# A change to a kernel

A Trainium2 kernel in Tile for eight cores. Each change is traced through the code before it is run; then its result is given, and at the end why.

## The inputs

From the reference program:

~~~python
kernel_name = 'mk_prb_d2_jaxref_r8_db9777'
~~~

The reference program's inputs, by name, type and shape, before any split over the cores:

~~~text
L0_attn_x: bfloat16 [8, 512, 128]
L0_attn_W1q: bfloat16 [128, 128]
L0_attn_b1q: bfloat16 [128]
L0_attn_W2q: bfloat16 [128, 128]
L0_attn_b2q: bfloat16 [128]
L0_attn_W1k: bfloat16 [128, 128]
L0_attn_b1k: bfloat16 [128]
L0_attn_W2k: bfloat16 [128, 128]
L0_attn_b2k: bfloat16 [128]
L0_attn_W1v: bfloat16 [128, 128]
L0_attn_b1v: bfloat16 [128]
L0_attn_W2v: bfloat16 [128, 128]
L0_attn_b2v: bfloat16 [128]
L0_attn_ln_w: bfloat16 [128]
L0_attn_ln_b: bfloat16 [128]
L0_ffn_w_gate: bfloat16 [352, 128]
L0_ffn_w_up: bfloat16 [352, 128]
L0_ffn_w_down: bfloat16 [128, 352]
L1_attn_Wq: bfloat16 [128, 1024]
L1_attn_bq: bfloat16 [1024]
L1_attn_Wk: bfloat16 [128, 64]
L1_attn_bk: bfloat16 [64]
L1_attn_Wv: bfloat16 [128, 64]
L1_attn_bv: bfloat16 [64]
L1_attn_Wo: bfloat16 [1024, 128]
L1_attn_bo: bfloat16 [128]
L1_ffn_Wg: bfloat16 [128, 8]
L1_ffn_bg: bfloat16 [8]
L1_ffn_W1: bfloat16 [8, 128, 512]
L1_ffn_b1: bfloat16 [8, 512]
L1_ffn_W2: bfloat16 [8, 512, 128]
L1_ffn_b2: bfloat16 [8, 128]
~~~

## The kernel

This version passes the check below. Lines that stand in the diff are not repeated here, as marked.

~~~python
from concourse import mybir
import concourse.bass as bass
dt = mybir.dt
F32 = dt.float32
BF = dt.bfloat16
# ... lines 6 to 11 stand in the diff
    every = ("core_a", "core_b", "hbm")
    return {
        "L0_attn_x": (every, None, None),
        "L0_ffn_w_gate": (every, None),
        "L0_ffn_w_up": (every, None),
        "L0_ffn_w_down": (every, None),
    }
def tok4(ap, b):
# ... lines 20 to 49 stand in the diff
    ve = pool.tile([128, n], F32, name="ve", tag=tag + "ve")
    rs = pool.tile([128, n], F32, name="rs", tag=tag + "rs")
    nm = pool.tile([128, n], F32, name="nm", tag=tag + "nm")
    for k in range(n):
        nc.vector.bn_stats(st[:, k, :], src(k))
        nc.vector.bn_aggr(mv[:, k, :], st[:, k, :])
    nc.vector.tensor_scalar(ve[:], mv[:, :, 1], eps, None, A.add)
    nc.gpsimd.tensor_tensor(rs[:], ve[:], mhalf[:, 0:n], A.pow)
    return mv, rs, nm
def neg_mean(nc, mv, rs, nm):
    nc.vector.scalar_tensor_tensor(nm[:], mv[:, :, 0], -1.0, rs[:], A.mult, A.mult)
def kernel(tc, ins, outs):
    nc = tc.nc
# ... lines 63 to 71 stand in the diff
        nc.sync.dma_start(out=x_sb[:], in_=ins["L0_attn_x"][0].rearrange("(b p) c -> p b c", p=128))
        wraw = wp.tile([88, 192], BF, name="wraw")
        nc.scalar.dma_start(out=wraw[0:44, 0:128], in_=ins["L0_ffn_w_gate"][:, :])
        nc.scalar.dma_start(out=wraw[44:88, 0:128], in_=ins["L0_ffn_w_up"][:, :])
        nc.scalar.dma_start(out=wraw[:, 128:192], in_=ins["L0_ffn_w_down"][:, :].flatten().rearrange("(p e) -> p e", e=64))
        w0 = {}
        for nm in ["W1q", "W1k", "W1v", "W2q", "W2k", "W2v"]:
            w0[nm] = wp.tile([128, 128], BF, name=nm)
        for nm in ["W1q", "W1k", "W1v"]:
            nc.sync.dma_start(out=w0[nm][:], in_=ins["L0_attn_" + nm][:, :])
        rows = wp.tile([16, 128], BF, name="rows")
        for i, nm in enumerate(["b1q", "b1k", "b1v", "b2q", "b2k"]):
            nc.sync.dma_start(out=rows[i:i + 1, :], in_=ins["L0_attn_" + nm][:].unsqueeze(0))
        for nm in ["W2q", "W2k", "W2v"]:
            nc.sync.dma_start(out=w0[nm][:], in_=ins["L0_attn_" + nm][:, :])
        nc.sync.dma_start(out=rows[5:13, :], in_=ins["L1_attn_bq"][:].rearrange("(j f) -> j f", f=128))
        nc.sync.dma_start(out=rows[13:14, 0:64], in_=ins["L1_attn_bk"][:].unsqueeze(0))
        nc.sync.dma_start(out=rows[13:14, 64:128], in_=ins["L1_attn_bk"][:].unsqueeze(0))
        NR = 14
        b2v_r = wp.tile([1, 128], BF, name="b2v_r")
        nc.sync.dma_start(out=b2v_r[:], in_=ins["L0_attn_b2v"][:].unsqueeze(0))
        lnw = wp.tile([128, 128], BF, name="lnw")
        nc.sync.dma_start(out=lnw[:], in_=ins["L0_attn_ln_w"][:].unsqueeze(0).to_broadcast([128, 128]))
        lnb = wp.tile([1, 128], BF, name="lnb")
        nc.sync.dma_start(out=lnb[:], in_=ins["L0_attn_ln_b"][:].unsqueeze(0))
        wk2 = wp.tile([128, 128], BF, name="wk2")
        nc.sync.dma_start(out=wk2[:, 0:64], in_=ins["L1_attn_Wk"][:, :])
        nc.sync.dma_start(out=wk2[:, 64:128], in_=ins["L1_attn_Wk"][:, :])
        wq = wp.tile([128, 1024], BF, name="wq")
        nc.sync.dma_start(out=wq[:], in_=ins["L1_attn_Wq"][:, :])
        wv = wp.tile([128, 64], BF, name="wv")
        nc.sync.dma_start(out=wv[:], in_=ins["L1_attn_Wv"][:, :])
        bv_r = wp.tile([1, 64], BF, name="bv_r")
        nc.sync.dma_start(out=bv_r[:], in_=ins["L1_attn_bv"][:].unsqueeze(0))
        wgt = wp.tile([128, 8], BF, name="wgt")
        nc.sync.dma_start(out=wgt[:], in_=ins["L1_ffn_Wg"][:, :])
        bg_r = wp.tile([1, 8], BF, name="bg_r")
        nc.sync.dma_start(out=bg_r[:], in_=ins["L1_ffn_bg"][:].unsqueeze(0))
        b2o = wp.tile([8, 128], BF, name="b2o")
        nc.sync.dma_start(out=b2o[:], in_=ins["L1_ffn_b2"][:, :])
        bo_r = wp.tile([1, 128], BF, name="bo_r")
        nc.sync.dma_start(out=bo_r[:], in_=ins["L1_attn_bo"][:].unsqueeze(0))
        b1r = wp.tile([8, 512], BF, name="b1r")
        nc.sync.dma_start(out=b1r[:], in_=ins["L1_ffn_b1"][:, :])
        mhalf = wp.tile([128, 4], F32, name="mhalf")
        V.memset(mhalf[:], -0.5)
        ones1 = wp.tile([1, 128], BF, name="ones1")
        V.memset(ones1[:], 1.0)
        onesc = wp.tile([128, 1], BF, name="onesc")
        V.memset(onesc[:], 1.0)
        cmean = wp.tile([128, 128], BF, name="cmean")
        V.memset(cmean[:], -0.125 / 256.0)
# ... lines 124 to 129 stand in the diff
        G.memset(ident[:], 0.0)
        G.affine_select(out=ident[:], in_=ident[:], compare_op=A.not_equal, fill=1.0, base=0, pattern=[[-1, 128]], channel_multiplier=1)
        identf = wp.tile([128, 128], F32, name="identf")
# ... lines 133 to 159 stand in the diff
            s1, s2 = cc.sems
            i1 = cc.remote_dma_broadcast_einops(gu_all[:], gu_my[:], remote_sem=s1, repeat="R p f -> S p R f")
# ... lines 162 to 169 stand in the diff
        for t in (wo[0:1, 0, 0:1], w1[0:1, 0, 0:1], w2[0:1, 0, 0, 0:1]):
            G.tensor_copy(t, gu_all[0:1, 0, 0:1])
# ... lines 172 to 192 stand in the diff
            ps = bank("qk0_ps")
            T.matmul(ps[:], lhsT=w0["W2" + n][:], rhs=hT[n][:], start=True, stop=True)
            qk0[n] = sb.tile([128, 512], BF, name="qk0" + n)
            S.activation(qk0[n][:], ps[:], AF.Identity, bias=cols[:, 3 + i:4 + i])
        qT0, kT0 = qk0["q"], qk0["k"]
        vps = bank("v0_ps")
        for b in range(4):
            T.matmul(vps[:, b * 128:(b + 1) * 128], lhsT=hT["v"][:, b * 128:(b + 1) * 128], rhs=w0["W2v"][:], start=True, stop=False)
# ... lines 201 to 216 stand in the diff
            n = 512 - 128 * jb
            T.matmul(ps[:, 0:n], lhsT=kT0[:, jb * 128:(jb + 1) * 128], rhs=qT0[:, jb * 128:512], start=True, stop=True)
# ... lines 219 to 298 stand in the diff
        rsum = sb.tile([128, 16, 4], F32, name="rsum")
        att = sb.tile([128, 4, 128], F32, name="att")
        pts = {}
        def qproj(j):
# ... lines 303 to 448 stand in the diff
                    hp = slice(hh * 64, hh * 64 + 64)
                    for ib in range(4):
                        c = slice(ib * 128, (ib + 1) * 128)
                        ps = two("s2_ps")
                        T.matmul(ps[:, 0, :], lhsT=qT[hp, j, c], rhs=kT[hp, :], start=True, stop=True)
                        mx = wk.tile([128, 1], F32, name="mx")
                        V.tensor_reduce(mx[:], ps[:, 0, :], X, A.max)
                        V.tensor_scalar(mx[:], mx[:], -0.125, None, A.mult)
                        p2 = wk.tile([128, 512], BF, name="p2")
                        S.activation(p2[:], ps[:, 0, :], AF.Exp, bias=mx[:], scale=0.125)
                        tp = bank("p2T_ps", BF)
                        for t in range(4):
                            T.transpose(tp[:, t * 128:(t + 1) * 128], p2[:, t * 128:(t + 1) * 128], ident[:])
                        p2T = wk.tile([128, 512], BF, name="p2T")
                        V.tensor_copy(p2T[:], tp[:, 0:512])
                        o2 = bank("o2_ps")
                        for t in range(4):
                            T.matmul(o2[:, 0:65], lhsT=p2T[:, t * 128:(t + 1) * 128], rhs=v_aug[:, t, :], start=(t == 0), stop=(t == 3))
# ... lines 467 to 487 stand in the diff
            cc.remote_dma_broadcast_einops(every[:], res[:].rearrange("p a b -> p (a b)"), remote_sem=recv, repeat="R p f -> S p R f")
            cc.wait_inc(recv, 16, acquire=[every[:]])
        nc.sync.dma_start(out=out[:, :, :].rearrange("r (p b) c -> p r b c", b=4), in_=every[:].rearrange("p r (b c) -> p r b c", c=128))
~~~

## The check

Each version is built for the chip and then run in the instruction-level simulator with its race detector on. The run must end, and the outputs must be finite and agree with the reference within bounds. A version can fail by a data race, a semaphore race, a deadlock, NaN or inf, wrong values, a read of memory that it has not written, or a refusal by the build. The simulator fills memory that was never written with NaN and refuses most reads of bytes that still belong to an earlier tile. Tile gives a tile its slot at its first write; tiles of one tag take their slots in the order in which the code first writes them, while other ready work may be reordered; a deadlock over slots is found when the kernel is built.

## Change 1, to the kernel above

~~~diff
--- before.py
+++ after.py
@@ -6,6 +6,7 @@
 A = mybir.AluOpType
 AF = mybir.ActivationFunctionType
 X = mybir.AxisListType.X
+ET = mybir.EngineType
 FR = dt.float32r
 SIXTH = (1.0 + 2.0**-17) / 6.0
 def input_shard_spec():
@@ -20,30 +21,45 @@
     return ap.rearrange("p (a b) -> p a b", b=4)[:, :, b]
 def bc(ap, n):
     return ap.unsqueeze(len(ap.shape)).to_broadcast(list(ap.shape) + [n])
-def fp4_scale(nc, pool, src, nb, tag, parts=128):
+def fp4_steps(nc, pool, src, nb, tag, scaled, parts=128):
+    n = nb * 16
+    p = slice(0, parts)
+    V = nc.vector
     amax = pool.tile([128, nb], F32, name="q_amax", tag=tag + "a")
     sc = pool.tile([128, nb], F32, name="q_sc", tag=tag + "s")
     inv = pool.tile([128, nb], F32, name="q_inv", tag=tag + "i")
-    p = slice(0, parts)
-    nc.vector.tensor_reduce(amax[p, :], src.rearrange("p (a b) -> p a b", b=16), X, A.max, apply_absolute_value=True)
-    nc.vector.tensor_scalar(sc[p, :], amax[p, :], SIXTH, 1e-12, A.mult, A.max)
-    nc.vector.reciprocal(inv[p, :], sc[p, :])
-    return sc, inv
-def fp4_round(nc, pool, src, inv, nb, tag, parts=128):
-    n = nb * 16
-    p = slice(0, parts)
-    blk = lambda t: t.rearrange("p (a b) -> p a b", b=16)
-    V = nc.vector
     xn = pool.tile([128, n], F32, name="q_xn", tag=tag + "x")
+    ex = pool.tile([128, n], dt.int32, name="q_ex", tag=tag + "b")
     c = pool.tile([128, n], BF, name="q_c", tag=tag + "c")
     t = pool.tile([128, n], BF, name="q_t", tag=tag + "t")
+    V.tensor_reduce(amax[p, :], blk(src), X, A.max, apply_absolute_value=True)
+    yield
+    V.tensor_scalar(sc[p, :], amax[p, :], SIXTH, 1e-12, A.mult, A.max)
+    yield
+    V.reciprocal(inv[p, :], sc[p, :])
+    yield
     V.tensor_tensor(blk(xn[p, :]), blk(src), bc(inv[p, :], 16), A.mult)
-    ex = pool.tile([128, n], dt.int32, name="q_ex", tag=tag + "b")
+    yield
     V.tensor_scalar(ex[p, :], xn[p, :].bitcast(dt.int32), 0x7F800000, None, A.bitwise_and)
+    yield
     V.tensor_scalar(c[p, :], ex[p, :].bitcast(F32), 1.0, 96.0, A.max, A.mult)
+    yield
     V.tensor_tensor(t[p, :], xn[p, :], c[p, :], A.add)
+    yield
     V.tensor_tensor(t[p, :], t[p, :], c[p, :], A.subtract)
-    return t
+    yield
+    for eng, dst, c0, w in scaled:
+        eng.tensor_tensor(blk(dst), blk(t[p, c0:c0 + w]), bc(sc[p, c0 // 16:(c0 + w) // 16], 16), A.mult)
+        yield
+def blk(ap):
+    return ap.rearrange("p (a b) -> p a b", b=16)
+def run(*gens, n=None):
+    gens = list(gens)
+    while gens and n != 0:
+        for g in list(gens):
+            if next(g, gens) is gens:
+                gens.remove(g)
+        n = None if n is None else n - 1
 def ln_stats(nc, pool, src, eps, mhalf, tag, n=1):
     st = pool.tile([128, n, 6], F32, name="st", tag=tag + "st")
     mv = pool.tile([128, n, 2], F32, name="mv", tag=tag + "mv")
@@ -63,9 +79,10 @@
     V, S, G, T = nc.vector, nc.scalar, nc.gpsimd, nc.tensor
     out = outs[0]
     with tc.sbuf_pool(name="w", bufs=1) as wp, tc.sbuf_pool(name="sb", bufs=1) as sb, \
-            tc.sbuf_pool(name="wk", bufs=2) as wk, tc.psum_pool(name="ps", bufs=1) as pp:
+            tc.sbuf_pool(name="wk", bufs=2) as wk, tc.psum_pool(name="ps", bufs=1) as pp, \
+            tc.manual_schedule(engines={ET.PE, ET.Activation, ET.DVE, ET.Pool}):
         def bank(name, dtype=F32):
-            return pp.tile([128, 512 if dtype == F32 else 1024], dtype, name=name, tag="b", bufs=4)
+            return pp.tile([128, 512 if dtype == F32 else 1024], dtype, name=name, tag="b", bufs=3)
         def two(name):
             return pp.tile([128, 2, 512], F32, name=name, tag="S", bufs=2)
         x_sb = wp.tile([128, 4, 128], BF, name="x_sb")
@@ -124,6 +141,11 @@
         v_aug = sb.tile([128, 4, 65], BF, name="v_aug")
         V.memset(v_aug[:], 1.0)
         g9 = sb.tile([128, 4, 8], BF, name="g9")
+        hq = [sb.tile([128, 384], BF, name="hq%d" % b) for b in range(4)]
+        for b in range(4):
+            V.memset(hq[b][:, 352:384], 0.0)
+        wdq = sb.tile([128, 384], BF, name="wdq")
+        V.memset(wdq[:, 352:384], 0.0)
         dummy = wp.tile([1, 4], F32, name="dummy")
         S.activation(dummy[:, 0:1], mhalf[0:1, 0:1], AF.Gelu)
         ident = wp.tile([128, 128], BF, name="ident")
@@ -133,27 +155,32 @@
         G.tensor_copy(identf[:], ident[:])
         identr = wp.tile([128, 128], FR, name="identr")
         G.tensor_copy(identr[:], ident[:])
+        lower = wp.tile([128, 8, 8], BF, name="lower")
+        G.memset(lower[:], 1.0)
+        G.affine_select(out=lower[:], in_=lower[:], compare_op=A.is_gt, fill=0.0, base=0, pattern=[[1, 8], [-1, 8]], channel_multiplier=0)
         maskT = wp.tile([128, 128], BF, name="maskT")
         G.memset(maskT[:], 1.0)
         G.affine_select(out=maskT[:], in_=maskT[:], compare_op=A.is_ge, fill=0.0, base=0, pattern=[[1, 128]], channel_multiplier=-1)
-        blk = lambda t: t.rearrange("p (a b) -> p a b", b=16)
         xn = sb.tile([128, 4, 128], F32, name="xn")
         xnb = sb.tile([128, 4, 128], BF, name="xnb")
         mv, rs, nm = ln_stats(nc, sb, lambda b: x_sb[:, b, :], 1e-5, mhalf, "l0", 4)
+        wgu = sb.tile([88, 128], F32, name="wgu")
+        wdn = sb.tile([88, 64], BF, name="wdn")
+        wq4 = fp4_steps(nc, sb, wraw[:], 12, "qw", [(V, wgu[:], 0, 128), (V, wdn[:], 128, 64)], parts=88)
+        run(wq4, n=6)
         neg_mean(nc, mv, rs, nm)
         for b in range(4):
             S.activation(xnb[:, b, :], x_sb[:, b, :], AF.Identity, bias=nm[:, b:b + 1], scale=rs[:, b:b + 1])
             V.tensor_scalar(xn[:, b, :], x_sb[:, b, :], mv[:, b, 0:1], rs[:, b:b + 1], A.subtract, A.mult)
-        wsc, winv = fp4_scale(nc, sb, wraw[:], 12, "qw", parts=88)
-        wt = fp4_round(nc, sb, wraw[:], winv, 12, "qw", parts=88)
-        wgu = sb.tile([88, 128], F32, name="wgu")
-        V.tensor_tensor(blk(wgu[:]), blk(wt[0:88, 0:128]), bc(wsc[0:88, 0:8], 16), A.mult)
-        wdn = sb.tile([88, 64], BF, name="wdn")
-        V.tensor_tensor(blk(wdn[:]), blk(wt[0:88, 128:192]), bc(wsc[0:88, 8:12], 16), A.mult)
+            run(wq4, n=1)
+        rps = bank("rps", BF)
+        T.transpose(rps[:, 0:NR], rows[0:NR, :], ident[0:NR, 0:NR])
+        cols = wp.tile([128, NR], F32, name="cols")
         ps = bank("wgu_ps")
         T.transpose(ps[:, 0:88], wgu[:], identf[0:88, 0:88])
         gu_my = sb.tile([128, 88], FR, name="gu_my")
         S.copy(gu_my[:], ps[:, 0:88])
+        S.copy(cols[:], rps[:, 0:NR])
         gu_all = sb.tile([128, 8, 88], FR, name="gu_all")
         wd_all = nc.dram_tensor("wd_all", [8, 88, 64], BF, kind="Internal")
         with tc.collective(replica_groups=[list(range(8))], shared_outs=[gu_all[:], wd_all[:, :, :]], sems=2) as cc:
@@ -162,8 +189,7 @@
             i2 = cc.remote_dma_broadcast_einops(wd_all[:, :, :], wdn[:], remote_sem=s2, repeat="R p f -> S R p f")
             cc.wait_inc(s1, i1, acquire=[gu_all[:]])
             cc.wait_inc(s2, i2, acquire=[wd_all[:, :, :]])
-        wdq = sb.tile([128, 352], BF, name="wdq")
-        nc.sync.dma_start(out=wdq[:], in_=wd_all[:, :, :].rearrange("r p f -> (r p f)").rearrange("(a n) -> a n", n=352))
+        nc.sync.dma_start(out=wdq[:, 0:352], in_=wd_all[:, :, :].rearrange("r p f -> (r p f)").rearrange("(a n) -> a n", n=352))
         wo = wp.tile([128, 8, 128], BF, name="wo")
         w1 = wp.tile([128, 8, 512], BF, name="w1")
         w2 = wp.tile([128, 8, 4, 128], BF, name="w2")
@@ -172,21 +198,21 @@
         nc.sync.dma_start(out=wo[:], in_=ins["L1_attn_Wo"][:, :].rearrange("(j p) f -> p j f", p=128))
         nc.sync.dma_start(out=w1[:], in_=ins["L1_ffn_W1"][:, :, :].rearrange("e f h -> f e h"))
         nc.sync.dma_start(out=w2[:], in_=ins["L1_ffn_W2"][:, :, :].rearrange("e (p c) f -> p e c f", c=4))
-        rps = bank("rps", BF)
-        T.transpose(rps[:, 0:NR], rows[0:NR, :], ident[0:NR, 0:NR])
-        cols = wp.tile([128, NR], F32, name="cols")
-        S.copy(cols[:], rps[:, 0:NR])
+        xq = sb.tile([128, 4, 128], F32, name="xq")
+        half = lambda t, g: t[:, 2 * g:2 * g + 2, :].rearrange("p a b -> p (a b)")
+        run(*[fp4_steps(nc, sb, half(xn, g), 16, "qx%d" % g, [(V, half(xq, g), 0, 256)]) for g in range(2)])
         ps = bank("xnT_ps", BF)
         for b in range(4):
             T.transpose(ps[:, b * 128:(b + 1) * 128], xnb[:, b, :], ident[:])
         xnT = sb.tile([128, 512], BF, name="xnT")
         S.copy(xnT[:], ps[:, 0:512])
-        hT = {}
+        hT, hps = {}, {}
         for i, n in enumerate("qkv"):
-            ps = bank("h_ps")
-            T.matmul(ps[:], lhsT=w0["W1" + n][:], rhs=xnT[:], start=True, stop=True)
+            hps[n] = bank("h_ps")
+            T.matmul(hps[n][:], lhsT=w0["W1" + n][:], rhs=xnT[:], start=True, stop=True)
+        for i, n in enumerate("qkv"):
             hT[n] = sb.tile([128, 512], BF, name="h" + n)
-            S.activation(hT[n][:], ps[:], AF.Gelu, bias=cols[:, i:i + 1])
+            S.activation(hT[n][:], hps[n][:], AF.Gelu, bias=cols[:, i:i + 1])
         S.activation(dummy[:, 1:2], hT["v"][0:1, 0:1], AF.Silu)
         qk0 = {}
         for i, n in enumerate("qk"):
@@ -201,16 +227,19 @@
             T.matmul(vps[:, b * 128:(b + 1) * 128], lhsT=ones1[:], rhs=b2v_r[:], start=False, stop=True)
         v0 = sb.tile([128, 4, 128], BF, name="v0")
         S.copy(v0[:].rearrange("p a b -> p (a b)"), vps[:])
-        xq = sb.tile([128, 4, 128], F32, name="xq")
-        xf = xn[:].rearrange("p a b -> p (a b)")
-        xsc, xinv = fp4_scale(nc, sb, xf, 32, "qx")
-        xt = fp4_round(nc, sb, xf, xinv, 32, "qx")
-        V.tensor_tensor(blk(xq[:].rearrange("p a b -> p (a b)")), blk(xt[:]), bc(xsc[:], 16), A.mult)
+        xqT = sb.tile([128, 512], FR, name="xqT")
         ps = bank("xqT_ps")
         for b in range(4):
             T.transpose(ps[:, b * 128:(b + 1) * 128], xq[:, b, :], identf[:])
-        xqT = sb.tile([128, 512], FR, name="xqT")
         S.copy(xqT[:], ps[:])
+        gus, sgs = {}, {}
+        def gate_up(b):
+            gus[b] = two("gu")
+            T.matmul(gus[b][:, 0, 0:352], lhsT=xqT[:, b * 128:(b + 1) * 128], rhs=gu_all[:, :, 0:44], start=True, stop=True)
+            T.matmul(gus[b][:, 1, 0:352], lhsT=xqT[:, b * 128:(b + 1) * 128], rhs=gu_all[:, :, 44:88], start=True, stop=True)
+        def silu(b):
+            sgs[b] = wk.tile([128, 352], F32, name="sg")
+            S.activation(sgs[b][:], gus[b][:, 0, 0:352], AF.Silu)
         sT = sb.tile([128, 4, 512], BF, name="sT")
         for jb in range(4):
             ps = bank("s0_ps")
@@ -219,80 +248,100 @@
             V.tensor_tensor(sT[:, jb, jb * 128:(jb + 1) * 128], ps[:, 0:128], maskT[:], A.mult)
             if n > 128:
                 S.copy(sT[:, jb, (jb + 1) * 128:512], ps[:, 128:n])
+        gate_up(0)
+        gate_up(1)
+        silu(0)
+        silu(1)
         o0 = bank("o0_ps")
         on = sb.tile([128, 4, 128], F32, name="on")
         for ib in range(4):
             for jb in range(ib + 1):
                 T.matmul(o0[:, ib * 128:(ib + 1) * 128], lhsT=sT[:, jb, ib * 128:(ib + 1) * 128], rhs=v0[:, jb, :], start=(jb == 0), stop=(jb == ib))
         mv, rs, nm = ln_stats(nc, sb, lambda b: o0[:, b * 128:(b + 1) * 128], 1e-5 * 128 * 256, mhalf, "l0o", 4)
-        neg_mean(nc, mv, rs, nm)
-        for ib in range(4):
-            S.activation(on[:, ib, :], o0[:, ib * 128:(ib + 1) * 128], AF.Identity, bias=nm[:, ib:ib + 1], scale=rs[:, ib:ib + 1])
-        G.tensor_tensor(on[:], on[:], lnw[:].unsqueeze(1).to_broadcast([128, 4, 128]), A.mult)
-        hq = {}
-        for b in range(4):
-            gu = two("gu")
-            T.matmul(gu[:, 0, 0:352], lhsT=xqT[:, b * 128:(b + 1) * 128], rhs=gu_all[:, :, 0:44], start=True, stop=True)
-            T.matmul(gu[:, 1, 0:352], lhsT=xqT[:, b * 128:(b + 1) * 128], rhs=gu_all[:, :, 44:88], start=True, stop=True)
-            sg = wk.tile([128, 352], F32, name="sg")
-            S.activation(sg[:], gu[:, 0, 0:352], AF.Silu)
-            h = wk.tile([128, 352], F32, name="h")
-            V.tensor_tensor(h[:], sg[:], gu[:, 1, 0:352], A.mult)
-            hsc, hinv = fp4_scale(nc, wk, h[:], 22, "qh")
-            ht = fp4_round(nc, wk, h[:], hinv, 22, "qh")
-            hq[b] = wk.tile([128, 352], BF, name="hq", bufs=4)
-            G.tensor_tensor(blk(hq[b][:]), blk(ht[:]), bc(hsc[:], 16), A.mult)
         ps = bank("wdT_ps", BF)
         wdT = sb.tile([128, 3, 128], BF, name="wdT")
-        for a, n in ((0, 128), (1, 128), (2, 96)):
-            T.transpose(ps[0:n, a * 128:(a + 1) * 128], wdq[:, a * 128:a * 128 + n], ident[:])
-        S.copy(wdT[:, 0:2, :].rearrange("p a b -> p (a b)"), ps[:, 0:256])
-        S.copy(wdT[0:96, 2, :], ps[0:96, 256:384])
-        S.activation(dummy[:, 2:3], sg[0:1, 0:1], AF.Exp)
-        hqT = sb.tile([128, 3, 512], BF, name="hqT")
+        for a in range(3):
+            T.transpose(ps[:, a * 128:(a + 1) * 128], wdq[:, a * 128:(a + 1) * 128], ident[:])
+        wdT_ps = ps
         x1 = sb.tile([128, 4, 128], F32, name="x1")
         xn2 = sb.tile([128, 4, 128], BF, name="xn2")
         xT = sb.tile([128, 512], BF, name="xT")
         kT = sb.tile([128, 512], BF, name="kT")
         qT = sb.tile([128, 8, 512], BF, name="qT")
         nb = sb.tile([128, 1], F32, name="nb")
-        for b in range(4):
-            c = slice(b * 128, (b + 1) * 128)
+        hqT = [sb.tile([128, 3, 128], BF, name="hqT%d" % b) for b in range(4)]
+        def hquant(b, last):
+            h = wk.tile([128, 352], F32, name="h")
+            V.tensor_tensor(h[:], sgs[b][:], gus[b][:, 1, 0:352], A.mult)
+            yield
+            yield from fp4_steps(nc, wk, h[:], 22, "qh", [(last, hq[b][:, 0:352], 0, 352)])
+        dps = {}
+        def down0(b):
             ps = bank("hT_ps", BF)
-            for a, n in ((0, 128), (1, 128), (2, 96)):
-                T.transpose(ps[0:n, a * 128:(a + 1) * 128], hq[b][:, a * 128:a * 128 + n], ident[:])
-            S.copy(hqT[:, 0:2, c], ps[:, 0:256].rearrange("p (a b) -> p a b", b=128))
-            S.copy(hqT[0:96, 2, c], ps[0:96, 256:384])
-            dps = bank("d_ps")
-            T.matmul(dps[:, 0:128], lhsT=ident[:], rhs=x_sb[:, b, :], start=True, stop=False)
-            T.matmul(dps[:, 0:128], lhsT=ones1[:], rhs=lnb[:], start=False, stop=False)
-            for a, n in ((0, 128), (1, 128), (2, 96)):
-                T.matmul(dps[:, 0:128], lhsT=hqT[0:n, a, c], rhs=wdT[0:n, a, :], start=False, stop=(a == 2))
-            V.tensor_tensor(x1[:, b, :], dps[:, 0:128], on[:, b, :], A.add)
-            mv, rs, nm = ln_stats(nc, wk, lambda k: x1[:, b, :], 1e-5, mhalf, "l1")
-            V.tensor_scalar(xn2[:, b, :], x1[:, b, :], mv[:, 0, 0:1], rs[:], A.subtract, A.mult)
+            for a in range(3):
+                T.transpose(ps[:, a * 128:(a + 1) * 128], hq[b][:, a * 128:(a + 1) * 128], ident[:])
+            S.copy(hqT[b][:].rearrange("p a b -> p (a b)"), ps[:, 0:384])
+            dps[b] = bank("d_ps")
+            T.matmul(dps[b][:, 0:128], lhsT=ident[:], rhs=x_sb[:, b, :], start=True, stop=False)
+            T.matmul(dps[b][:, 0:128], lhsT=ones1[:], rhs=lnb[:], start=False, stop=False)
+            for a in range(3):
+                T.matmul(dps[b][:, 0:128], lhsT=hqT[b][:, a, :], rhs=wdT[:, a, :], start=False, stop=(a == 2))
+        lns = {}
+        def norm1(g):
+            for b in (2 * g, 2 * g + 1):
+                V.tensor_tensor(x1[:, b, :], dps[b][:, 0:128], on[:, b, :], A.add)
+            lns[g] = ln_stats(nc, wk, lambda k: x1[:, 2 * g + k, :], 1e-5, mhalf, "l1", 2)
+        def front(g):
+            mv, rs, nm = lns[g]
             ps = bank("xT_ps", BF)
-            T.transpose(ps[:, 0:128], xn2[:, b, :], ident[:])
-            S.copy(xT[:, c], ps[:, 0:128])
-            if b % 2:
-                c = slice((b - 1) * 128, (b + 1) * 128)
-                ps = bank("k_ps")
-                T.matmul(ps[:, 0:256], lhsT=wk2[:], rhs=xT[:, c], start=True, stop=True)
-                T.matmul(ps[:, 256:512], lhsT=wq[:, 0:128], rhs=xT[:, c], start=True, stop=True)
-                V.tensor_scalar(kT[:, c], ps[:, 0:256], cols[:, 13:14], None, A.add)
-                S.activation(qT[:, 0, c], ps[:, 256:512], AF.Identity, bias=cols[:, 5:6])
-            if b == 1:
-                smp = two("smp")
-                T.matmul(smp[:, 0, 0:256], lhsT=qT[0:64, 0, 0:128], rhs=kT[0:64, 0:256], start=True, stop=True)
-                T.matmul(smp[:, 1, 0:256], lhsT=qT[64:128, 0, 0:128], rhs=kT[64:128, 0:256], start=True, stop=True)
-                rm = sb.tile([128, 2], F32, name="rm")
-                V.tensor_reduce(rm[:], smp[:, :, 0:256], X, A.max)
-                rmb = sb.tile([128, 2], BF, name="rmb")
-                V.tensor_copy(rmb[:], rm[:])
-                nbp = bank("nb_ps")
-                T.matmul(nbp[:, 0:1], lhsT=cmean[:], rhs=rmb[:, 0:1], start=True, stop=False)
-                T.matmul(nbp[:, 0:1], lhsT=cmean[:], rhs=rmb[:, 1:2], start=False, stop=True)
-                V.tensor_scalar(nb[:], nbp[:, 0:1], 20.0, None, A.subtract)
+            for k in range(2):
+                b = 2 * g + k
+                V.tensor_scalar(xn2[:, b, :], x1[:, b, :], mv[:, k, 0:1], rs[:, k:k + 1], A.subtract, A.mult)
+                T.transpose(ps[:, k * 128:(k + 1) * 128], xn2[:, b, :], ident[:])
+            c = slice(g * 256, (g + 1) * 256)
+            S.copy(xT[:, c], ps[:, 0:256])
+            kps = bank("k_ps")
+            qps = bank("q0_ps")
+            T.matmul(kps[:, 0:256], lhsT=wk2[:], rhs=xT[:, c], start=True, stop=True)
+            T.matmul(qps[:, 0:256], lhsT=wq[:, 0:128], rhs=xT[:, c], start=True, stop=True)
+            V.tensor_scalar(kT[:, c], kps[:, 0:256], cols[:, 13:14], None, A.add)
+            S.activation(qT[:, 0, c], qps[:, 0:256], AF.Identity, bias=cols[:, 5:6])
+        q0, q1 = hquant(0, G), hquant(1, G)
+        run(q0, q1, n=4)
+        neg_mean(nc, mv, rs, nm)
+        for ib in range(4):
+            S.activation(on[:, ib, :], o0[:, ib * 128:(ib + 1) * 128], AF.Identity, bias=nm[:, ib:ib + 1], scale=rs[:, ib:ib + 1])
+        S.copy(wdT[:].rearrange("p a b -> p (a b)"), wdT_ps[:, 0:384])
+        G.tensor_tensor(on[:], on[:], lnw[:].unsqueeze(1).to_broadcast([128, 4, 128]), A.mult)
+        gate_up(2)
+        gate_up(3)
+        silu(2)
+        silu(3)
+        S.activation(dummy[:, 2:3], sgs[3][0:1, 0:1], AF.Exp)
+        run(q0, q1)
+        down0(0)
+        down0(1)
+        q2, q3 = hquant(2, G), hquant(3, V)
+        run(q2, q3, n=5)
+        norm1(0)
+        run(q2, q3, n=2)
+        front(0)
+        run(q2, q3)
+        down0(2)
+        down0(3)
+        smp = two("smp")
+        T.matmul(smp[:, 0, 0:256], lhsT=qT[0:64, 0, 0:128], rhs=kT[0:64, 0:256], start=True, stop=True)
+        T.matmul(smp[:, 1, 0:256], lhsT=qT[64:128, 0, 0:128], rhs=kT[64:128, 0:256], start=True, stop=True)
+        rm = sb.tile([128, 2], F32, name="rm")
+        V.tensor_reduce(rm[:], smp[:, :, 0:256], X, A.max)
+        rmb = sb.tile([128, 2], BF, name="rmb")
+        V.tensor_copy(rmb[:], rm[:])
+        norm1(1)
+        nbp = bank("nb_ps")
+        T.matmul(nbp[:, 0:1], lhsT=cmean[:], rhs=rmb[:, 0:1], start=True, stop=False)
+        T.matmul(nbp[:, 0:1], lhsT=cmean[:], rhs=rmb[:, 1:2], start=False, stop=True)
+        V.tensor_scalar(nb[:], nbp[:, 0:1], 20.0, None, A.subtract)
+        front(1)
         ao = sb.tile([128, 4, 1024], BF, name="ao")
         aoT = sb.tile([128, 8, 512], BF, name="aoT")
         sums = sb.tile([128, 16, 4], F32, name="sums")
@@ -303,146 +352,177 @@
             ps = bank("q_ps")
             T.matmul(ps[:], lhsT=wq[:, j * 128:(j + 1) * 128], rhs=xT[:], start=True, stop=True)
             V.tensor_scalar(qT[:, j, :], ps[:], cols[:, 5 + j:6 + j], None, A.add)
-        def scores(j):
-            pts[j] = []
-            for t in range(4):
-                ps = two("s_ps")
-                for hh in range(2):
-                    T.matmul(ps[:, hh, :], lhsT=kT[hh * 64:hh * 64 + 64, t * 128:(t + 1) * 128], rhs=qT[hh * 64:hh * 64 + 64, j, :], start=True, stop=True)
-                pt = wk.tile([128, 2, 512], BF, name="pt", tag="pt", bufs=10)
-                S.activation(pt[:], ps[:], AF.Exp, bias=nb[:], scale=0.125)
-                pts[j].append(pt)
-        def av(j):
+        def scores(j, t):
+            ps = two("s_ps")
             for hh in range(2):
-                ops = bank("o_ps")
-                ov = ops[:, 0:260].rearrange("p (a b) -> p a b", b=65)
-                for ib in range(4):
-                    for t in range(4):
-                        T.matmul(ov[:, ib, :], lhsT=pts[j][t][:, hh, ib * 128:(ib + 1) * 128], rhs=v_aug[:, t, :], start=(t == 0), stop=(t == 3))
-                hd = 2 * j + hh
-                V.tensor_copy(sums[:, hd, :], ov[:, :, 64])
-                V.reciprocal(rsum[:, hd, :], sums[:, hd, :])
-                V.tensor_tensor(ao[:, :, hd * 64:(hd + 1) * 64], ov[:, :, 0:64], bc(rsum[:, hd, :], 64), A.mult)
-        def rest(fin):
-            T.matmul(fin[:], lhsT=ones1[:], rhs=bo_r[:].unsqueeze(1).to_broadcast([1, 4, 128]), start=True, stop=False)
-            for b in range(4):
-                T.matmul(fin[:, b * 128:(b + 1) * 128], lhsT=tok4(x1T[:], b), rhs=identr[:], start=False, stop=False)
-                T.matmul(fin[:, b * 128:(b + 1) * 128], lhsT=gT[:, b * 128:(b + 1) * 128], rhs=b2o[:], start=False, stop=False)
-        def wo_mm(j, fin):
+                T.matmul(ps[:, hh, :], lhsT=kT[hh * 64:hh * 64 + 64, t * 128:(t + 1) * 128], rhs=qT[hh * 64:hh * 64 + 64, j, :], start=True, stop=True)
+            pt = wk.tile([128, 2, 512], BF, name="pt", tag="pt", bufs=10)
+            S.activation(pt[:], ps[:], AF.Exp, bias=nb[:], scale=0.125)
+            pts[j, t] = pt
+        def av(j, hh):
+            ops = bank("o_ps")
+            ov = ops[:, 0:260].rearrange("p (a b) -> p a b", b=65)
+            for ib in range(4):
+                for t in range(4):
+                    T.matmul(ov[:, ib, :], lhsT=pts[j, t][:, hh, ib * 128:(ib + 1) * 128], rhs=v_aug[:, t, :], start=(t == 0), stop=(t == 3))
+            hd = 2 * j + hh
+            V.tensor_copy(sums[:, hd, :], ov[:, :, 64])
+            V.reciprocal(rsum[:, hd, :], sums[:, hd, :])
+            V.tensor_tensor(ao[:, :, hd * 64:(hd + 1) * 64], ov[:, :, 0:64], bc(rsum[:, hd, :], 64), A.mult)
+        def ao_t(j):
             tp = bank("aoT_ps", BF)
             for b in range(4):
                 T.transpose(tp[:, b * 128:(b + 1) * 128], ao[:, b, j * 128:(j + 1) * 128], ident[:])
             V.tensor_copy(aoT[:, j, :], tp[:, 0:512])
+        def wo_mm(j, fin):
             for b in range(4):
                 T.matmul(fin[:, b * 128:(b + 1) * 128], lhsT=tok4(aoT[:, j, :], b), rhs=wo[:, j, :], start=False, stop=(j == 7 and b == 3))
-        scores(0)
-        vp = bank("v_ps")
-        for b in range(4):
-            T.matmul(vp[:, b * 64:(b + 1) * 64], lhsT=xT[:, b * 128:(b + 1) * 128], rhs=wv[:], start=True, stop=False)
-            T.matmul(vp[:, b * 64:(b + 1) * 64], lhsT=ones1[:], rhs=bv_r[:], start=False, stop=True)
-        V.tensor_copy(v_aug[:, :, 0:64], vp[:, 0:256].rearrange("p (a b) -> p a b", b=64))
-        qproj(1)
-        scores(1)
-        qproj(2)
-        lg = bank("lg_ps")
-        for b in range(4):
-            T.matmul(lg[:, b * 8:(b + 1) * 8], lhsT=tok4(xT[:], b), rhs=wgt[:], start=True, stop=False)
-            T.matmul(lg[:, b * 8:(b + 1) * 8], lhsT=ones1[:], rhs=bg_r[:], start=False, stop=True)
-        lgv = lg[:, 0:32].rearrange("p (a b) -> p a b", b=8)
-        gm = sb.tile([128, 4], F32, name="gm")
-        V.tensor_reduce(gm[:], lgv, X, A.max)
-        gz = sb.tile([128, 4, 8], F32, name="gz")
-        V.tensor_tensor(gz[:], lgv, bc(gm[:], 8), A.subtract)
-        ge = sb.tile([128, 4, 8], F32, name="ge")
-        S.activation(ge[:], gz[:], AF.Exp)
-        gs = sb.tile([128, 4], F32, name="gs")
-        V.tensor_reduce(gs[:], ge[:], X, A.add)
-        V.reciprocal(gs[:], gs[:])
-        gp = sb.tile([128, 4, 8], F32, name="gp")
-        V.tensor_tensor(gp[:], ge[:], bc(gs[:], 8), A.mult)
-        rank = sb.tile([128, 4, 8], F32, name="rank")
-        V.memset(rank[:], 0.0)
-        cmp = sb.tile([128, 4, 8], F32, name="cmp")
-        for e in range(8):
-            if e > 0:
-                V.tensor_tensor(cmp[:, :, 0:e], gp[:, :, e:e + 1].to_broadcast([128, 4, e]), gp[:, :, 0:e], A.is_gt)
-            V.tensor_tensor(cmp[:, :, e:8], gp[:, :, e:e + 1].to_broadcast([128, 4, 8 - e]), gp[:, :, e:8], A.is_ge)
-            V.memset(cmp[:, :, e:e + 1], 0.0)
-            V.tensor_tensor(rank[:], rank[:], cmp[:], A.add)
-        gsel = sb.tile([128, 4, 8], F32, name="gsel")
-        V.scalar_tensor_tensor(gsel[:], rank[:], 1.5, gp[:], A.is_lt, A.mult)
-        gs2 = sb.tile([128, 4], F32, name="gs2")
-        V.tensor_reduce(gs2[:], gsel[:], X, A.add)
-        V.tensor_scalar(gs2[:], gs2[:], 1e-8, None, A.add)
-        V.reciprocal(gs2[:], gs2[:])
+        def fin_x1(fin):
+            T.matmul(fin[:], lhsT=ones1[:], rhs=bo_r[:].unsqueeze(1).to_broadcast([1, 4, 128]), start=True, stop=False)
+            for b in range(4):
+                T.matmul(fin[:, b * 128:(b + 1) * 128], lhsT=tok4(x1T[:], b), rhs=identr[:], start=False, stop=False)
+        def fin_b2(fin):
+            for b in range(4):
+                T.matmul(fin[:, b * 128:(b + 1) * 128], lhsT=gT[:, b * 128:(b + 1) * 128], rhs=b2o[:], start=False, stop=False)
+        def vproj():
+            vp = bank("v_ps")
+            for b in range(4):
+                T.matmul(vp[:, b * 64:(b + 1) * 64], lhsT=xT[:, b * 128:(b + 1) * 128], rhs=wv[:], start=True, stop=False)
+                T.matmul(vp[:, b * 64:(b + 1) * 64], lhsT=ones1[:], rhs=bv_r[:], start=False, stop=True)
+            V.tensor_copy(v_aug[:, :, 0:64], vp[:, 0:256].rearrange("p (a b) -> p a b", b=64))
         gate = sb.tile([128, 4, 8], F32, name="gate")
-        V.tensor_tensor(gate[:], gsel[:], bc(gs2[:], 8), A.mult)
-        V.tensor_copy(g9[:], gate[:])
-        av(0)
-        qproj(3)
-        scores(2)
+        def gating():
+            lg = bank("lg_ps")
+            for b in range(4):
+                T.matmul(lg[:, b * 8:(b + 1) * 8], lhsT=tok4(xT[:], b), rhs=wgt[:], start=True, stop=False)
+                T.matmul(lg[:, b * 8:(b + 1) * 8], lhsT=ones1[:], rhs=bg_r[:], start=False, stop=True)
+            lgv = lg[:, 0:32].rearrange("p (a b) -> p a b", b=8)
+            gm = sb.tile([128, 4], F32, name="gm")
+            V.tensor_reduce(gm[:], lgv, X, A.max)
+            yield
+            gz = sb.tile([128, 4, 8], F32, name="gz")
+            V.tensor_tensor(gz[:], lgv, bc(gm[:], 8), A.subtract)
+            yield
+            ge = sb.tile([128, 4, 8], F32, name="ge")
+            S.activation(ge[:], gz[:], AF.Exp)
+            yield
+            gs = sb.tile([128, 4], F32, name="gs")
+            V.tensor_reduce(gs[:], ge[:], X, A.add)
+            yield
+            V.reciprocal(gs[:], gs[:])
+            yield
+            gp = sb.tile([128, 4, 8], F32, name="gp")
+            V.tensor_tensor(gp[:], ge[:], bc(gs[:], 8), A.mult)
+            yield
+            other = gp[:].unsqueeze(2).to_broadcast([128, 4, 8, 8])
+            mine = gp[:].unsqueeze(3).to_broadcast([128, 4, 8, 8])
+            gt = sb.tile([128, 4, 8, 8], BF, name="gt")
+            V.tensor_tensor(gt[:], other, mine, A.is_gt)
+            yield
+            eq = sb.tile([128, 4, 8, 8], BF, name="eq")
+            V.tensor_tensor(eq[:], other, mine, A.is_equal)
+            yield
+            V.tensor_tensor(eq[:], eq[:], lower[:].unsqueeze(1).to_broadcast([128, 4, 8, 8]), A.mult)
+            yield
+            V.tensor_tensor(gt[:], gt[:], eq[:], A.add)
+            yield
+            rank = sb.tile([128, 4, 8], F32, name="rank")
+            V.tensor_reduce(rank[:], gt[:], X, A.add)
+            yield
+            gsel = sb.tile([128, 4, 8], F32, name="gsel")
+            V.scalar_tensor_tensor(gsel[:], rank[:], 1.5, gp[:], A.is_lt, A.mult)
+            yield
+            gs2 = sb.tile([128, 4], F32, name="gs2")
+            V.tensor_reduce(gs2[:], gsel[:], X, A.add)
+            yield
+            V.tensor_scalar(gs2[:], gs2[:], 1e-8, None, A.add)
+            yield
+            V.reciprocal(gs2[:], gs2[:])
+            yield
+            V.tensor_tensor(gate[:], gsel[:], bc(gs2[:], 8), A.mult)
+            yield
+            V.tensor_copy(g9[:], gate[:])
+            yield
+            tp = bank("gT_ps", BF)
+            for b in range(4):
+                T.transpose(tp[0:8, b * 128:(b + 1) * 128], g9[:, b, :], ident[:])
+            V.tensor_copy(gT[:], tp[0:8, 0:512])
+            yield
         gT = sb.tile([8, 512], BF, name="gT")
-        tp = bank("gT_ps", BF)
-        for b in range(4):
-            T.transpose(tp[0:8, b * 128:(b + 1) * 128], g9[:, b, :], ident[:])
-        V.tensor_copy(gT[:], tp[0:8, 0:512])
-        ps = bank("x1T_ps")
-        for b in range(4):
-            T.transpose(ps[:, b * 128:(b + 1) * 128], x1[:, b, :], identf[:])
         x1T = sb.tile([128, 512], FR, name="x1T")
-        V.tensor_copy(x1T[:], ps[:])
-        ps = bank("b1T_ps", BF)
         b1T = wp.tile([128, 4, 8], F32, name="b1T")
-        for cc in range(4):
-            T.transpose(ps[:, cc * 8:cc * 8 + 8], b1r[:, :].rearrange("e (p c) -> e p c", c=4)[:, :, cc], ident[0:8, 0:8])
-        V.tensor_copy(b1T[:].rearrange("p a b -> p (a b)"), ps[:, 0:32])
-        fin = bank("fin_ps")
-        rest(fin)
-        wo_mm(0, fin)
-        for j in range(1, 8):
-            if j < 5:
-                qproj(j + 3)
-            if j < 6:
-                scores(j + 2)
-            av(j)
-            wo_mm(j, fin)
-        V.tensor_copy(att[:], fin[:].rearrange("p (a b) -> p a b", b=128))
-        smm = sb.tile([128, 2], F32, name="smm")
-        sflat = sums[:].rearrange("p a b -> p (a b)")
-        V.tensor_reduce(smm[:, 0:1], sflat, X, A.min)
-        V.tensor_reduce(smm[:, 1:2], sflat, X, A.max)
-        okl = sb.tile([128, 1], F32, name="okl")
-        V.tensor_scalar(okl[:], smm[:, 0:1], 1e-30, None, A.is_ge)
-        okb = sb.tile([128, 1], BF, name="okb")
-        V.scalar_tensor_tensor(okb[:], smm[:, 1:2], 1e30, okl[:], A.is_le, A.mult)
-        ps = bank("flag_ps")
-        T.matmul(ps[0:1, 0:1], lhsT=okb[:], rhs=onesc[:], start=True, stop=True)
-        flag = sb.tile([1, 1], dt.int32, name="flag")
-        V.tensor_copy(flag[:], ps[0:1, 0:1])
+        def x1_t():
+            ps = bank("x1T_ps")
+            for b in range(4):
+                T.transpose(ps[:, b * 128:(b + 1) * 128], x1[:, b, :], identf[:])
+            V.tensor_copy(x1T[:], ps[:])
+        def b1_t():
+            ps = bank("b1T_ps", BF)
+            for cc in range(4):
+                T.transpose(ps[:, cc * 8:cc * 8 + 8], b1r[:, :].rearrange("e (p c) -> e p c", c=4)[:, :, cc], ident[0:8, 0:8])
+            V.tensor_copy(b1T[:].rearrange("p a b -> p (a b)"), ps[:, 0:32])
+        gating_steps = gating()
+        fin = None
+        for s in range(32):
+            j, t = divmod(s, 4)
+            scores(j, t)
+            if s == 0:
+                qproj(1)
+                vproj()
+            elif s == 1:
+                qproj(2)
+            elif s == 2:
+                x1_t()
+            elif s == 3:
+                b1_t()
+            if j > 0:
+                if t == 0:
+                    if j == 2:
+                        fin = pp.tile([128, 512], F32, name="fin", tag="fin", bufs=1)
+                        fin_x1(fin)
+                    if j > 1:
+                        wo_mm(j - 2, fin)
+                    av(j - 1, 0)
+                elif t == 1:
+                    av(j - 1, 1)
+                elif t == 2:
+                    if j < 6:
+                        qproj(j + 2)
+                else:
+                    ao_t(j - 1)
+            if s > 1:
+                run(gating_steps, n=1)
+            if s == 25:
+                run(gating_steps)
+                fin_b2(fin)
         acc = sb.tile([128, 4, 128], F32, name="acc")
         res = sb.tile([128, 4, 128], BF, name="res")
-        hts = {}
-        def up(e):
-            hts[e] = wk.tile([128, 4, 512], BF, name="ht", tag="ht", bufs=3)
-            for cc in range(4):
-                if cc % 2 == 0:
-                    ups = two("up_ps")
-                T.matmul(ups[:, cc % 2, :], lhsT=w1[:, e, :].rearrange("f (p c) -> f p c", c=4)[:, :, cc], rhs=xT[:], start=True, stop=True)
-                S.activation(hts[e][:, cc, :], ups[:, cc % 2, :], AF.Gelu_apprx_tanh, bias=b1T[:, cc, e:e + 1])
-        def down(e):
-            yps = bank("y_ps")
-            dst = res if e == 7 else acc
-            for b in range(4):
-                for cc in range(4):
-                    T.matmul(yps[:, b * 128:(b + 1) * 128], lhsT=tok4(hts[e][:, cc, :], b), rhs=w2[:, e, cc, :], start=(cc == 0), stop=(cc == 3))
+        hts, yps = {}, {}
+        def up(u):
+            ups = two("up_ps")
+            e, h = divmod(u, 2)
+            hts[u] = wk.tile([128, 2, 512], BF, name="ht", tag="ht", bufs=4)
+            for k in range(2):
+                T.matmul(ups[:, k, :], lhsT=w1[:, e, :].rearrange("f (p c) -> f p c", c=4)[:, :, 2 * h + k], rhs=xT[:], start=True, stop=True)
+            for k in range(2):
+                S.activation(hts[u][:, k, :], ups[:, k, :], AF.Gelu_apprx_tanh, bias=b1T[:, 2 * h + k, e:e + 1])
+        def down(u):
+            e, h = divmod(u, 2)
+            if h == 0:
+                yps[e] = bank("y_ps")
+            for k in range(2):
+                for b in range(4):
+                    T.matmul(yps[e][:, b * 128:(b + 1) * 128], lhsT=tok4(hts[u][:, k, :], b), rhs=w2[:, e, 2 * h + k, :], start=(h == 0 and k == 0 and b == 0), stop=(h == 1 and k == 1 and b == 3))
+        def add_expert(e, dst):
             for b in range(4):
                 if e == 0:
-                    V.tensor_scalar(acc[:, b, :], yps[:, b * 128:(b + 1) * 128], gate[:, b, e:e + 1], None, A.mult)
+                    V.tensor_scalar(dst[:, b, :], yps[e][:, b * 128:(b + 1) * 128], gate[:, b, e:e + 1], None, A.mult)
                 else:
-                    V.scalar_tensor_tensor(dst[:, b, :], yps[:, b * 128:(b + 1) * 128], gate[:, b, e:e + 1], acc[:, b, :], A.mult, A.add)
+                    V.scalar_tensor_tensor(dst[:, b, :], yps[e][:, b * 128:(b + 1) * 128], gate[:, b, e:e + 1], acc[:, b, :], A.mult, A.add)
         def true_max_attention():
-            fin2 = pp.tile([128, 512], F32, name="fin2", tag="b", bufs=4)
-            rest(fin2)
+            fin2 = bank("fin2")
+            fin_x1(fin2)
+            fin_b2(fin2)
             for j in range(8):
                 for hh in range(2):
                     hd = 2 * j + hh
@@ -467,21 +547,46 @@
                         rz = wk.tile([128, 1], F32, name="rz")
                         V.reciprocal(rz[:], o2[:, 64:65])
                         V.tensor_scalar(ao[:, ib, hd * 64:(hd + 1) * 64], o2[:, 0:64], rz[:], None, A.mult)
+                ao_t(j)
                 wo_mm(j, fin2)
             V.tensor_copy(att[:], fin2[:].rearrange("p (a b) -> p a b", b=128))
         up(0)
-        for e in range(7):
-            if e < 6:
-                up(e + 1)
-            down(e)
-            if e == 5:
-                ok = nc.values_load(flag[0:1, 0:1], min_val=0, max_val=128)
-                with tc.If(ok < 128):
-                    true_max_attention()
-                V.tensor_tensor(acc[:], acc[:], att[:], A.add)
-            if e == 6:
-                up(7)
-        down(7)
+        wo_mm(6, fin)
+        av(7, 0)
+        up(1)
+        av(7, 1)
+        smm = sb.tile([128, 2], F32, name="smm")
+        sflat = sums[:].rearrange("p a b -> p (a b)")
+        V.tensor_reduce(smm[:, 0:1], sflat, X, A.min)
+        V.tensor_reduce(smm[:, 1:2], sflat, X, A.max)
+        okl = sb.tile([128, 1], F32, name="okl")
+        V.tensor_scalar(okl[:], smm[:, 0:1], 1e-30, None, A.is_ge)
+        okb = sb.tile([128, 1], BF, name="okb")
+        V.scalar_tensor_tensor(okb[:], smm[:, 1:2], 1e30, okl[:], A.is_le, A.mult)
+        down(0)
+        up(2)
+        ao_t(7)
+        down(1)
+        add_expert(0, acc)
+        flp = bank("flag_ps")
+        T.matmul(flp[0:1, 0:1], lhsT=okb[:], rhs=onesc[:], start=True, stop=True)
+        flag = sb.tile([1, 1], dt.int32, name="flag")
+        V.tensor_copy(flag[:], flp[0:1, 0:1])
+        up(3)
+        wo_mm(7, fin)
+        V.tensor_copy(att[:], fin[:].rearrange("p (a b) -> p a b", b=128))
+        for u in range(4, 16):
+            up(u)
+            down(u - 2)
+            if u % 2:
+                add_expert(u // 2 - 1, acc)
+        down(14)
+        down(15)
+        ok = nc.values_load(flag[0:1, 0:1], min_val=0, max_val=128)
+        with tc.If(ok < 128):
+            true_max_attention()
+        V.tensor_tensor(acc[:], acc[:], att[:], A.add)
+        add_expert(7, res)
         every = sb.tile([128, 8, 512], BF, name="every")
         with tc.collective(replica_groups=[list(range(8))], shared_outs=[every[:]], sems=1) as cc:
             (recv,) = cc.sems
~~~

### Trace

1. Hunks in order.
   - `ET` added.
   - `fp4_scale`/`fp4_round` merged into generator `fp4_steps`; `blk` moved to module level; `run` added.
   - `tc.manual_schedule` over PE, Activation, DVE, Pool; tag `b` goes 4→3 banks.
   - New zero-padded `hq0..3` and `wdq` [128,384]; new `lower`.
   - Weight quantization interleaved with `xn`; `rps`/`cols` earlier; `wdq` DMA into 0:352.
   - `xq` in two halves (tags `qx0*`, `qx1*`); three `h_ps` banks live together.
   - `gate_up`, `silu` split out; padded transposes of `wdq` and `hq`; `down0`, `norm1`, `front`.
   - Attention becomes a 32-step loop with `fin` in its own tag; gating is a generator with a new rank.
   - Experts in half units `up(u)`, `down(u)`; the fallback `If` moves after `down(15)`.

2. PSUM space: `b` has 3 banks, `S` has 2 tiles of 4 KiB, making 4 banks, and `fin` 1. The sum is 8 of 8 banks, so it fits exactly.

3. Does `run(wq4, n=6)` plus four single steps finish the weights? Steps 1–6 are amax, sc, inv, xn, ex, c. The four loop trips take t add, t subtract, `wgu`, `wdn`. The generator stays suspended at its last `yield`, but both outputs are already issued before `T.transpose(ps[:, 0:88], wgu[:], ...)` and the broadcast of `wdn`. Complete. In `run`, `next(g, gens) is gens` removes only exhausted generators, and `n=None` runs to the end.

4. With each engine in code order, can a slot wait point forward? A first write must not need a release by a later instruction on the same engine, or by one that depends on it or on work behind it.
   - `hps`: `rps`, `wgu_ps` and `xnT_ps` have their copies before the q, k, v matmuls; 3 live of 3. The Gelu activations free them before `ps = bank("qk0_ps")`.
   - `o0` and `wdT_ps` are live together, 2 of 3. Both are read before `down0(0)`.
   - `down0(0)`, `down0(1)`: `d0`, `d1` plus one `hT_ps`, 3 of 3; the second `hT_ps` follows the copy of the first. `norm1(0)` reads both `d` banks before `front(0)` takes `xT_ps`, `k_ps`, `q0_ps`.
   - `down0(2)`, `down0(3)` again fill 3; `norm1(1)` stands before `nbp`. No forward wait in the front section.

5. Tag `S`: `gu0`, `gu1` fill both slots. `gate_up(2)` comes after `run(q0, q1, n=4)`, whose first step reads `gus[b][:, 1, ...]`, and after `silu(0)`, `silu(1)`. `smp` comes after q2 and q3 have read their tiles. `sg` with 2 slots follows the same order: `silu(2)` writes after `h` of block 0 consumed `sgs[0]`. The `qh*` tags have 2 slots for q0 and q1; q2 and q3 start after `run(q0, q1)`, and their slot waits point to earlier Pool products, which depend only on earlier instructions.

6. Is the padding defined? `V.memset(hq[b][:, 352:384], 0.0)` and `V.memset(wdq[:, 352:384], 0.0)` cover columns 352–383; the quantizer and the DMA cover 0–351. The third transposed chunk then has rows 96–127 zero on both sides, so each product adds zero. Four `hq` tiles in a one-buffer pool might share a slot, but `w0[nm]` already keeps six named tiles live in a one-buffer pool, so untagged tiles go by name. Every byte has a writer.

7. Attention loop. s=0: scores(0,0), `qproj(1)`, `vproj`. s=1: `qproj(2)`. s=2: `x1_t`, gating step 1. s=3: `b1_t`, gating step 2, which last reads `lg`; only `b1T_ps` is taken in between. s=4: `av(0, 0)`; s=5: `av(0, 1)`; s=6: `qproj(3)`, before its use at s=12; s=7: `ao_t(0)`. s=8: `fin_x1`, then `wo_mm(0)`. s=31: `ao_t(6)`; afterwards `wo_mm(6)`, `av(7, ...)`, `ao_t(7)`, `wo_mm(7)`. At most 6 `pt` tiles are live against 10 slots. Gating has 18 yields, so `gT` is written at s=19, before `fin_b2` at s=25.

8. Does the new rank equal the old? `other` holds gp[f] and `mine` gp[e]. `lower` keeps 1 where e−f > 0. Rank[e] counts gp[f] > gp[e], plus ties with f < e. The old code used `is_gt` against lower-indexed targets and `is_ge` against higher-indexed targets, which gives the same count. Counts up to 7 are exact in BF, the sum goes to F32, and the broadcasts need three free dims; the Trainium skill gives the two-tensor instruction 3-D patterns, with partitions carried separately. Equal.

9. Are the expert accumulation flags sound? `start=(h == 0 and k == 0 and b == 0)` starts only the first 128 columns. The PSUM page of the Trainium skill says a first-flagged matmul clears the bits of the whole 2 KiB bank on its quadrants, here all four, and later matmuls without the flag overwrite clear columns. So b=1..3 at k=0 overwrite, and k=1 and h=1 accumulate. No other start enters that bank before `add_expert`. `fin` likewise is started once, over 512 columns, by `fin_x1`. Sums are complete.

10. Expert order: `up(0)`, `up(1)`, `up(2)` around `down(0)`, so three of four `ht` slots. In the loop u=5 gives `down(3)` then `add_expert(1)`; u=15 gives `down(13)` then `add_expert(6)`. Then `down(14)`, `down(15)`, the `If`, `acc += att`, and `add_expert(7, res)`. Each expert is added once.

11. Can the fallback starve? `yps[7]` and `fin2` hold two `b` banks through the `If`, leaving one. `p2T_ps` is copied to `p2T` before `o2` is first written, and `o2` is read by the reciprocal and the scale before the next `p2T_ps`. `aoT_ps` follows them. One bank suffices, provided slots come from a free pool and not strict rotation; the Tile scheduler allocates from one, and the earlier version held `fin` through many allocations of tag `b` with four banks. `ao_t(j)` before `wo_mm(j, fin2)` restores the transposes that left `wo_mm`.

12. Engine rules and ordering: Pool touches only SBUF operands (`on`, `hq`, `lower`). `neg_mean` for `l0o` still uses the outer `mv, rs, nm`, since `front` binds its own. `flag` is computed after `av(7, 1)` completes `sums`. The SBUF balance is small: `ht` shrinks from 12 to 8 KiB, against a few KiB of additions.

13. Weighing: the riskiest accesses are the three-bank `b` tag around `yps[7]` with `fin2`, and the single start per expert bank. Step 11 closes the first through the copy to `p2T`; step 9 closes the second through the bank-wide clear. The left-out behaviour of `manual_schedule` is the remaining doubt. The forecast is that the check passes.

Verdict before the run: it passes the check (chance of passing: 82 in 100).

### Result

The version deadlocked.

~~~text
concourse.bass_interp.DeadlockException: Deadlock detected!
Tile fin2_1564 (needed by I-1563, BassTileConditionalBlock from kernel.py::586) is waiting for a slot of tag 'b' of pool 'ps' (bufs=3); only 1 of that tag's slots is held (by y_ps_1532), but this control-flow block can't start until as many are free as its body uses.
If the tiles on a line above must be live at the same time, raise bufs= for their tag or give some of them another tag.
Core 0, ins I-3063, InstTensorTensor from kernel.py::588 deadlocked waiting for instruction I-3062, InstTensorCopy from kernel.py::552 to complete in instruction I-3063
Core 0, ins I-3063, InstTensorTensor from kernel.py::588 deadlocked waiting for instruction I-1563, BassTileConditionalBlock from kernel.py::586 to start in instruction I-3063
Core 0, ins I-3064, InstTensorScalarPtr from kernel.py::521 deadlocked waiting for instruction I-3063, InstTensorTensor from kernel.py::588 to complete in instruction I-3064
Core 0, ins I-3065, InstTensorScalarPtr from kernel.py::521 deadlocked waiting for instruction I-3063, InstTensorTensor from kernel.py::588 to complete in instruction I-3065
Core 0, ins I-3065, InstTensorScalarPtr from kernel.py::521 deadlocked waiting for instruction I-3064, InstTensorScalarPtr from kernel.py::521 to start in instruction I-3065
Core 0, ins I-3066, InstTensorScalarPtr from kernel.py::521 deadlocked waiting for instruction I-3065, InstTensorScalarPtr from kernel.py::521 to start in instruction I-3066
Core 0, ins I-3067, InstTensorScalarP
~~~

## Trying a fix

The message says that the block at line 586, `with tc.If(ok < 128):`, cannot start: tag `b` has 3 slots, `y_ps_1532` holds one, and the block needs as many free at entry as its body uses. `yps[7]`, filled by `down(14)` and `down(15)`, is read only by `add_expert(7, res)` at line 521. That read follows line 588, `acc += att`, which waits for the block and its copy into `att`. This closes a circle. Step 11 counted one remaining bank as enough for `p2T_ps`, `o2_ps` and `aoT_ps`; beside `fin2` the body takes two more. Moving the `If` behind `down(15)`, ahead of `add_expert(7, res)`, set this off. The repair must read `yps[7]` before the block. An extra bank is unavailable, since PSUM is full at 8. The message is cut; its printed rest is this chain.

~~~diff
--- before.py
+++ after.py
@@ -583,9 +583,9 @@
         down(14)
         down(15)
+        add_expert(7, acc)
         ok = nc.values_load(flag[0:1, 0:1], min_val=0, max_val=128)
         with tc.If(ok < 128):
             true_max_attention()
-        V.tensor_tensor(acc[:], acc[:], att[:], A.add)
-        add_expert(7, res)
+        V.tensor_tensor(res[:], acc[:], att[:], A.add)
         every = sb.tile([128, 8, 512], BF, name="every")
         with tc.collective(replica_groups=[list(range(8))], shared_outs=[every[:]], sems=1) as cc:
~~~

Expert 7 now goes into `acc` before the `If`, so `yps[7]` gives its bank back without waiting for the block. All 3 banks of `b` are then free, against `fin2`, `p2T_ps` and `o2_ps` at the peak. `res` receives `acc + att` afterwards, one rounding to BF as before; only the F32 order of addition differs. No space is added. The remaining risk is a race or wrong value elsewhere that the deadlock hid. Chance of passing: 88 in 100.

The patched version passed the check.

The run confirms that the block starts once `yps[7]` is read before it, and that values and race checks hold in the simulator; the patched version was not run on a chip. The patch cures the fault for the check and gives up only expert 7's place as last addend. "The repair must read `yps[7]` before the block" is too strong: that tile could also take the `fin` bank, idle after the copy into `att`. "`fin2`, `p2T_ps` and `o2_ps` at the peak" is not borne out either: `p2T_ps` is copied to `p2T` before `o2_ps` is first written, so within one pass of the loop the two are not live together. The message shows only that the two free slots were fewer than the body was counted to use, and it does not print that count. Nor does the output tell whether the check's inputs take the arm, so its pass is not evidence for the values that the arm computes.

## Why change 1 failed

The rule is the message's own: this conditional block can't start until as many slots of tag `b` are free as its body uses. Before the change, the `If` stood inside `if e == 5`, where `down(5)` had already read its `y_ps` tile and `att` had been copied out of `fin`. No `b` tile then waited on the block, and four banks were there for its body.

On a chip. The build stops while the instructions are being ordered, so no program exists and nothing reaches a chip.

The trace in hindsight. Step 11 reached the right place and closed it wrongly. It treated the arm as ordinary instructions that take and release slots one at a time beside a held tile. Tile schedules an `If` as a discrete unit, which was already a reason to ask for the body's slots as a whole before it starts.

Its remark on the earlier kernel is true and speaks for a free pool, but it says nothing about starting a block with a slot held.

Step 4 checked forward waits only for the "front section", and step 10 listed `down(15)`, the `If` and `add_expert(7, res)` in order. Step 11 then named the slot that crosses the block, but no step asked whether the block could start while that slot was held. Step 13 named the right risk and dismissed it.

To carry over. When a change moves a Tile `If` or lowers `bufs`, count the slots its body uses of each tag as needed together before it starts, add every tile of that tag that the body does not use and that is first written before the block and last used after it, and compare with `bufs`. The number of the body's tiles that are live at one moment can be smaller than the number of slots it uses: here step 11 found one slot enough beside `fin2`, and two free slots did not let the block start.
